# A change to a kernel

A Trainium2 kernel in Tile for eight cores. Each change is traced through the code before it is run; then its result is given, and at the end why.

## The inputs

From the reference program:

~~~python
kernel_name = 'mk_early_fusion_d1_tok_img1024_r4_4831ce'
~~~

The reference program's inputs, by name, type and shape, before any split over the cores:

~~~text
x: bfloat16 [16, 3, 96, 96]
txt: bfloat16 [16, 32, 256]
L0_tok_cls_token: bfloat16 [1, 1, 256]
L0_tok_cls_pos_embedding: bfloat16 [1, 1, 256]
L0_tok_ln1_g: bfloat16 [768]
L0_tok_ln1_b: bfloat16 [768]
L0_tok_W: bfloat16 [768, 256]
L0_tok_bias: bfloat16 [256]
L0_tok_ln2_g: bfloat16 [256]
L0_tok_ln2_b: bfloat16 [256]
L0_attn_wq: bfloat16 [256, 256]
L0_attn_wk: bfloat16 [256, 256]
L0_attn_wv: bfloat16 [256, 256]
L0_ffn_shared_up: bfloat16 [1, 256, 1024]
L0_ffn_shared_down: bfloat16 [1, 1024, 256]
L0_ffn_routed_up: bfloat16 [8, 256, 1024]
L0_ffn_routed_down: bfloat16 [8, 1024, 256]
L0_ffn_router_w: bfloat16 [256, 8]
~~~

## The kernel

This version passes the check below.

~~~python
import numpy as np
import ml_dtypes
from concourse import mybir
from concourse.libnrt import PhysicalAddress
from concourse.replica_groups import get_dma_mask_from_physical, logical_to_physical_core_id
BF = mybir.dt.bfloat16
F32 = mybir.dt.float32
F16 = mybir.dt.float16
ALU = mybir.AluOpType
ACT = mybir.ActivationFunctionType
AX = mybir.AxisListType
EPS = 1e-5
NP_, NT = 72, 66
NTOK = NP_ + NT
def input_shard_spec():
    s = ("core_a", "core_b", "hbm")
    return {"x": (s, None, None, None), "txt": (s, None, None)}
def _consts():
    bf = ml_dtypes.bfloat16
    ppos = np.tile(np.arange(1, 37), 2)
    tpos = np.concatenate([np.tile(np.arange(37, 69), 2), [0, 0]])
    pos = np.concatenate([ppos, tpos]).astype(np.float32)
    i = np.arange(128, dtype=np.float32)
    theta = np.power(np.float32(10000.0), -2.0 * (i - 1.0) / 256).astype(np.float32)
    ang = (pos[:, None] * theta[None, :]).astype(np.float32)
    cos, sin = np.cos(ang).T, np.sin(ang).T
    rope = (np.stack([cos, sin, -sin], 1) / 4.0).reshape(128, 414)
    yy, xx = np.meshgrid(np.arange(6), np.arange(6), indexing="ij")
    omega = np.arange(64, dtype=np.float32) / np.float32(63)
    omega = (1.0 / np.power(np.float32(10000.0), omega)).astype(np.float32)
    y = yy.reshape(-1)[:, None].astype(np.float32) * omega[None]
    x = xx.reshape(-1)[:, None].astype(np.float32) * omega[None]
    pe = np.concatenate([np.sin(x), np.cos(x), np.sin(y), np.cos(y)], 1).astype(np.float32)
    pe2 = np.concatenate([pe, pe], 0)
    pb = np.repeat([0, 1], 36)
    tb = np.concatenate([np.repeat([0, 1], 32), [0, 1]])
    bat = np.concatenate([pb, tb])
    cbb = np.zeros((72, 276), np.float32)
    for r in range(72):
        cbb[r, pb[r] * 69 + ppos[r]] = 1
    for r in range(66):
        cbb[r, 138 + tb[r] * 69 + tpos[r]] = 1
    return rope.astype(np.float16), pe2, cbb.astype(bf)
def kernel(tc, ins, outs):
    nc = tc.nc
    out = outs[0]
    rope_c, pe_c, cbb_c = _consts()
    pe_c = pe_c.astype(np.float16)
    pe_c = np.concatenate([pe_c, -pe_c.astype(np.float32).mean(1, keepdims=True)], 1).astype(np.float16)
    rope_d = nc.inline_tensor(rope_c, name="ropec")
    pe_d = nc.inline_tensor(pe_c, name="pec")
    cbb_d = nc.inline_tensor(cbb_c, name="cbbc")
    V, S, G, T = nc.vector, nc.scalar, nc.gpsimd, nc.tensor
    with tc.sbuf_pool(name="sb", bufs=1) as sb, tc.sbuf_pool(name="hid", bufs=5) as hp, \
            tc.psum_pool(name="ps", bufs=5) as ps, tc.psum_pool(name="pacc", bufs=1) as pacc:
        def bank(name, dt=F32):
            return ps.tile([128, 512 if dt == F32 else 1024], dt, name=name, tag="bank")
        with tc.manual_schedule():
            S.preload_act_table_set("abs_reciprocal_sqrt_and_small")
            XP = slice(64, 112)
            xs = sb.tile([112, 2, 6, 96], BF, name="xs")
            wsb = sb.tile([49, 16, 256], BF, name="wsb")
            idb = sb.tile([128, 128], BF, name="idb")
            msk = sb.tile([112, 16, 3], BF, name="msk")
            cbb = sb.tile([72, 276], BF, name="cbb")
            cf = sb.tile([128, 414], F16, name="cf")
            pe = sb.tile([NP_, 257], F16, name="pe")
            gst = sb.tile([112, 2, 48], BF, name="gst")
            tin = sb.tile([NT, 256], BF, name="tin")
            tps = sb.tile([NT, 256], BF, name="tps")
            wq = sb.tile([128, 2, 256], BF, name="wq")
            wk = sb.tile([128, 2, 256], BF, name="wk")
            wv = sb.tile([128, 2, 256], BF, name="wv")
            g2 = sb.tile([NP_, 256], BF, name="g2")
            b2 = sb.tile([NP_, 256], BF, name="b2")
            rwb = sb.tile([128, 2, 8], BF, name="rwb")
            lrow = sb.tile([100, 72], F16, name="lrow")
            x = ins["x"]
            wview = ins["L0_tok_W"].rearrange("(ph pw c) d -> c ph pw d", ph=16, pw=16, c=3)
            def ldx(e, b, c):
                e.dma_start(out=xs[64 + c * 16:80 + c * 16, b], in_=x[b, c].rearrange("(hp ph) w -> ph hp w", ph=16))
            def ldw(e, c):
                e.dma_start(out=wsb[c * 16:c * 16 + 16], in_=wview[c])
            SP = nc.sync
            def row1(ap):
                return ap.rearrange("(a d) -> a d", a=1)
            dum = sb.tile([128, 512], BF, name="dum")
            V.memset(dum[:], 0.0)
            def ldgb(e, k, nm):
                e.dma_start(out=gst[XP, k], in_=ins[nm].rearrange("(a p f) -> a p f", a=1, p=16).to_broadcast([3, 16, 48]))
            ldgb(G, 0, "L0_tok_ln1_g")
            V.memset(msk[XP], 0.0)
            V.memset(msk[64:80, :, 0], 1.0)
            V.memset(msk[64:96, :, 1], 1.0)
            V.memset(msk[64:80, :, 1], 0.0)
            V.memset(msk[96:112, :, 2], 1.0)
            ldx(G, 1, 2)
            ldw(G, 2)
            ldw(G, 1)
            G.dma_start(out=wsb[48:49, 15, :], in_=row1(ins["L0_tok_bias"]))
            for b, c in ((0, 0), (0, 1), (0, 2), (1, 0), (1, 1)):
                ldx(SP, b, c)
            ldw(SP, 0)
            ldgb(SP, 1, "L0_tok_ln1_b")
            SP.dma_start(out=tin[0:64], in_=ins["txt"].rearrange("b t d -> (b t) d"))
            G.dma_start(out=tin[64:66], in_=ins["L0_tok_cls_token"].rearrange("a b d -> (a b) d").to_broadcast([2, 256]))
            G.dma_start(out=tps[64:66], in_=ins["L0_tok_cls_pos_embedding"].rearrange("a b d -> (a b) d").to_broadcast([2, 256]))
            G.dma_start(out=b2[:], in_=row1(ins["L0_tok_ln2_b"]).to_broadcast([NP_, 256]))
            G.dma_start(out=pe[:], in_=pe_d[:])
            G.memset(idb[:], 0.0)
            G.affine_select(out=idb[:], in_=idb[:], compare_op=ALU.not_equal, fill=1.0, base=0, pattern=[[-1, 128]], channel_multiplier=1)
            G.memset(lrow[:], 0.0)
            G.tensor_copy(out=lrow[0:72], in_=idb[0:72, 0:72])
            G.dma_start(out=rwb[:], in_=ins["L0_ffn_router_w"].rearrange("(c p) e -> p c e", p=128))
            SP.dma_start(out=wq[:], in_=ins["L0_attn_wq"].rearrange("(p r) i -> p r i", r=2))
            SP.dma_start(out=wk[:], in_=ins["L0_attn_wk"].rearrange("(p r) i -> p r i", r=2))
            ups, dns = [], []
            srcs = [(ins["L0_ffn_shared_up"], ins["L0_ffn_shared_down"], 0)]
            srcs += [(ins["L0_ffn_routed_up"], ins["L0_ffn_routed_down"], e) for e in range(8)]
            for i in range(9):
                ups.append(sb.tile([128, 2, 1024], BF, name=f"u{i}"))
                dns.append(sb.tile([128, 8, 256], BF, name=f"d{i}"))
            def ldu(i):
                SP.dma_start(out=ups[i][:], in_=srcs[i][0][srcs[i][2]].rearrange("(c p) f -> p c f", p=128))
            def ldd(i):
                SP.dma_start(out=dns[i][:], in_=srcs[i][1][srcs[i][2]].rearrange("(p c) d -> p c d" if i else "(c p) d -> p c d", c=8))
            SP.dma_start(out=g2[:], in_=row1(ins["L0_tok_ln2_g"]).to_broadcast([NP_, 256]))
            SP.dma_start(out=wv[:], in_=ins["L0_attn_wv"].rearrange("(r p) i -> p r i", r=2))
            ldu(0)
            SP.dma_start(out=cf[:], in_=rope_d[:])
            SP.dma_start(out=cbb[:], in_=cbb_d[:])
            ldu(1)
            for i in range(2, 8):
                ldu(i)
                ldd(i - 2)
            ldd(6)
            ldu(8)
            ldd(7)
            for c0 in (0, 4):
                SP.dma_start(out=dns[8][:, c0:c0 + 4], in_=srcs[8][1][7].rearrange("(p c) d -> p c d", c=8)[:, c0:c0 + 4])
            ones = sb.tile([112, 4], BF, name="ones")
            V.memset(ones[:], 1.0)
            V.memset(xs[0:64], 0.0)
            xsq = sb.tile([112, 72, 16], BF, name="xsq")
            S.copy(out=xsq[0:64], in_=dum[0:64, 0:16].unsqueeze(1).to_broadcast([64, 72, 16]))
            oneh = sb.tile([100, 1], F16, name="oneh")
            V.memset(oneh[:], 0.0)
            V.memset(oneh[96:98], 1.0)
            V.memset(oneh[96:97], 0.0)
            eps_t = sb.tile([128, 1], F32, name="eps_t")
            V.memset(eps_t[:], EPS)
            mab = sb.tile([100, 2], F32, name="mab")
            V.memset(mab[96:100, 0:1], 0.0)
            V.memset(mab[96:97, 0:1], -1.0 / 768)
            V.memset(mab[96:100, 1:2], 1.0)
            V.memset(mab[96:97, 1:2], 0.0)
            xg = sb.tile([49, 16, 100], F16, name="xg")
            V.memset(xg[0:48, :, 72:96], 0.0)
            V.memset(xg[32:49, 15, :], 0.0)
            V.memset(xg[32:49, 15, 97:98], 1.0)
            y = [pacc.tile([128, 512], F32, name=f"y{dc}") for dc in range(2)]
            pfin = pacc.tile([128, 512], F32, name="pfin")
            def warm(k, src=None, n=128):
                a = dum if src is None else src
                for _ in range(k):
                    T.matmul(pfin[:, 0:n], lhsT=a[:, 0:128], rhs=a[:, 0:n], start=True, stop=True)
            warm(6, None, 512)
            pgb = y[1]
            gbs = sb.tile([112, 16], BF, name="gbs")
            xv = xs[:].rearrange("p b h (w q) -> p (b h w) q", q=16)
            pst = bank("pst")
            ps2 = bank("ps2")
            R = slice(96, 100)
            h = {}
            h["T"] = sb.tile([NT, 258], F16, name="hT")
            row = sb.tile([100, 6, 72], F32, name="row")
            gsel = sb.tile([112, 16, 3], BF, name="gsel")
            gv = gst[:].rearrange("p k (w c) -> p k w c", c=3)
            V.tensor_tensor(out=gsel[XP], in0=gv[XP, 0], in1=msk[XP], op=ALU.mult)
            with nc.allow_low_precision(reason="one of the three is not zero"):
                V.tensor_reduce(out=gbs[XP], in_=gsel[XP], axis=AX.X, op=ALU.add)
            V.tensor_copy(out=xg[0:48, :, 96], in_=gbs[XP])
            for b in range(2):
                bs = slice(b * 36, b * 36 + 36)
                V.tensor_tensor(out=xg[0:48, :, bs].rearrange("p q n -> p n q"), in0=xv[XP, bs, :],
                                in1=gbs[XP].unsqueeze(1).to_broadcast([48, 36, 16]), op=ALU.mult)
                S.activation(out=xsq[XP, bs, :], in_=xv[XP, bs, :], func=ACT.Square)
            for b in range(2):
                for dst, src in ((pst, xv), (ps2, xsq)):
                    for q in range(16):
                        T.matmul(dst[R, b * 36:b * 36 + 36], lhsT=ones[:], rhs=src[:, b * 36:b * 36 + 36, q], start=(q == 0), stop=(q == 15))
            S.activation(out=row[R, 1], in_=pst[R, 0:72], func=ACT.Square, scale=1.0 / 768)
            V.tensor_tensor(out=xg[0:48, :, 97:100], in0=gv[XP, 1], in1=msk[XP], op=ALU.mult)
            V.scalar_tensor_tensor(out=row[R, 2], in0=ps2[R, 0:72], scalar=1.0 / 768, in1=row[R, 1], op0=ALU.mult, op1=ALU.subtract)
            V.tensor_scalar(out=row[R, 0], in0=pst[R, 0:72], scalar1=mab[R, 0:1], scalar2=None, op0=ALU.mult)
            S.activation(out=row[R, 3], in_=row[R, 2], func=ACT.Abs_reciprocal_sqrt, bias=eps_t[R], scale=1.0)
            S.copy(out=h["T"][0:64, 0:256], in_=tin[0:64])
            cv = sb.tile([128, 385], BF, name="cv")
            G.memset(cv[:, 0:384], -1.0 / 256)
            G.memset(cv[:, 384:385], 1.0 / 256)
            G.tensor_scalar(out=cv[:, 128:256], in0=idb[:], scalar1=-1.0 / 256, scalar2=None, op0=ALU.add)
            badd = sb.tile([NP_, 256], F32, name="badd")
            G.tensor_tensor(out=badd[:], in0=b2[:], in1=pe[:, 0:256], op=ALU.add)
            rw = sb.tile([128, 2, 8], F32, name="rw")
            resb = sb.tile([69, 2, 256], F32, name="resb")
            idq = sb.tile([69, 69], BF, name="idq")
            h["P"] = sb.tile([NP_, 258], F16, name="hP")
            V.memset(h["T"][:, 256:257], 1.0)
            rope = cf[:, 0:414].rearrange("p (s n) -> p s n", s=3)
            rqk = sb.tile([128, 4, 2, 69], F16, name="rqk")
            vb_ = sb.tile([69, 2, 258], F16, name="vb_")
            V.memset(vb_[:, :, 257:258], 1.0)
            aTb = sb.tile([128, 2, 2, 69], F16, name="aTb")
            def bn(src, n, name):
                st = sb.tile([128, 6], F32, name="st_" + name)
                V.bn_stats(out=st[:n], in_=src)
                return st
            def ag(st, n, out_):
                V.bn_aggr(out=out_, in_=st[:n])
            def rst(n, name, var, bias=None, scale=1.0):
                r = sb.tile([128, 1], F32, name="rs_" + name)
                S.activation(out=r[:n], in_=var, func=ACT.Abs_reciprocal_sqrt,
                             bias=(eps_t[:n] if bias is None else bias), scale=scale)
                return r
            def tr_cen(pt, hx, n, rhs):
                for ic in range(2):
                    o = pt[:, ic * n:(ic + 1) * n]
                    T.matmul(o, lhsT=hx[:, ic * 128:(ic + 1) * 128], rhs=rhs, start=True, stop=False)
                    T.matmul(o, lhsT=hx[:, 257:258].to_broadcast([n, 128]), rhs=rhs, start=False, stop=True)
            def mm_qk(pq, n, cols, qk):
                w = wT["qk"[qk]]
                for s, r_ in enumerate((0, 1, 0)):
                    o = (qk * 3 + s) * n
                    for ic in range(2):
                        T.matmul(pq[:, o:o + n], lhsT=w[:, ic, r_, :], rhs=cols(ic), start=(ic == 0), stop=(ic == 1))
            def rope_mul(pq, n, tab, nm_, step):
                pqv = pq[:, 0:6 * n].rearrange("p (k s m) -> p k s m", k=2, s=3)
                t = sb.tile([128, 2, 2, n], F16, name=f"t{step}{nm_}")
                if step == 0:
                    V.tensor_tensor(out=t[:], in0=pqv[:, :, 0:2], op=ALU.mult,
                                    in1=tab[:, 0, :].unsqueeze(1).unsqueeze(1).to_broadcast([128, 2, 2, n]))
                else:
                    V.tensor_tensor(out=t[:], in0=pqv[:, :, 1:3], op=ALU.mult,
                                    in1=tab[:, 1:3, :].unsqueeze(1).to_broadcast([128, 2, 2, n]))
                return t[:].rearrange("p k s n -> p (k s) n")
            ptw, wT = {}, {}
            def tr_w(nm, w):
                ptw[nm] = bank("pt" + nm, BF)
                for ic in range(2):
                    for r in range(2):
                        T.transpose(ptw[nm][:, (ic * 2 + r) * 128:(ic * 2 + r + 1) * 128], w[:, r, ic * 128:(ic + 1) * 128], idb)
            def cp_w(nm):
                wT[nm] = sb.tile([128, 2, 2, 128], BF, name="wT" + nm)
                S.copy(out=wT[nm][:].rearrange("p a b c -> p (a b c)"), in_=ptw[nm][:, 0:512])
            nb = sb.tile([NP_, 4], F32, name="nb")
            jb = sb.tile([NP_, 256], BF, name="jb")
            pA = [bank("pA"), y[0]]
            kq = lambda q: 49 if q == 15 else 48
            for c in range(2):
                for q in range(16):
                    T.matmul(pA[c][:100, 0:128], lhsT=xg[0:kq(q), q, :], rhs=wsb[0:kq(q), q, c * 128:c * 128 + 128], start=(q == 0), stop=(q == 15))
            V.tensor_tensor(out=h["T"][64:66, 0:256], in0=tin[64:66], in1=tps[64:66], op=ALU.add)
            V.scalar_tensor_tensor(out=row[R, 4], in0=row[R, 2], scalar=EPS, in1=row[R, 3], op0=ALU.add, op1=ALU.mult)
            V.scalar_tensor_tensor(out=lrow[R], in0=row[R, 4], scalar=mab[R, 1:2], in1=row[R, 0], op0=ALU.mult, op1=ALU.add)
            mvT = sb.tile([NT, 2], F32, name="mvT")
            ag(bn(h["T"][:, 0:256], NT, "aT"), NT, mvT[:])
            uc = sb.tile([100, 256], F16, name="uc")
            ucs = sb.tile([100, 2], F16, name="ucs")
            with nc.allow_low_precision(reason="the sums stand beside the sixteen-bit rows they are sums of"):
                for c in range(2):
                    S.activation(out=uc[:, c * 128:c * 128 + 128], in_=pA[c][:100, 0:128], func=ACT.Copy, accum_out=ucs[:, c:c + 1])
                    if c == 0:
                        S.activation(out=jb[:], in_=b2[:], func=ACT.Copy, accum_out=nb[:, 0:1])
            rsT = rst(NT, "aT", mvT[:, 1:2])
            dgT = sb.tile([NT, NT], F16, name="dgT")
            S.activation(out=dgT[:], in_=idb[:NT, :NT], func=ACT.Copy, scale=rsT[:NT])
            pU, pU2 = bank("pU"), y[0]
            def ln2_half(c):
                T.matmul(pU[:72, c * 128:c * 128 + 128], lhsT=lrow[:], rhs=uc[:, c * 128:c * 128 + 128], start=True, stop=True)
            ln2_half(0)
            V.tensor_scalar(out=h["T"][:, 257:258], in0=mvT[:, 0:1], scalar1=-1.0, scalar2=None, op0=ALU.mult)
            tr_w("q", wq)
            ln2_half(1)
            for c in range(2):
                T.matmul(pU[:72, 256:257], lhsT=lrow[:], rhs=ucs[:, c:c + 1], start=(c == 0), stop=(c == 1))
            T.matmul(pU2[:72, 0:256], lhsT=lrow[:], rhs=uc[:], start=True, stop=True)
            T.matmul(pU2[:72, 256:257], lhsT=lrow[:], rhs=oneh[:], start=True, stop=True)
            yy = pU[:72, 0:256]
            tr_w("k", wk)
            pwv = bank("pwv")
            for ic in range(2):
                for r in range(2):
                    T.matmul(pwv[:, ic * 256:(ic + 1) * 256], lhsT=wv[:, r, ic * 128:(ic + 1) * 128],
                             rhs=cv[:, 128 - r * 128:384 - r * 128], start=(r == 0), stop=(r == 1))
            for ic in range(2):
                for r in range(2):
                    T.matmul(pgb[:, 300 + ic:301 + ic], lhsT=wv[:, r, ic * 128:(ic + 1) * 128], rhs=cv[:, 384:385],
                             start=(r == 0), stop=(r == 1))
            patT = bank("patT")
            tr_cen(patT, h["T"], NT, dgT[:])
            mng = sb.tile([72, 3], F32, name="mng")
            ssq = sb.tile([72, 1], F32, name="ssq")
            zz = sb.tile([NP_, 256], F32, name="zz")
            sqs = sb.tile([72, 256], BF, name="sqs")
            S.activation(out=mng[:, 2:3], in_=pU2[:72, 256:257], func=ACT.Square, scale=EPS ** 0.5)
            S.activation(out=sqs[:], in_=pU2[:72, 0:256], func=ACT.Square, accum_out=ssq[:])
            wT["q"] = sb.tile([128, 2, 2, 128], BF, name="wTq")
            V.tensor_copy(out=wT["q"][:].rearrange("p a b c -> p (a b c)"), in_=ptw["q"][:, 0:512])
            V.scalar_tensor_tensor(out=nb[:, 1:2], in0=nb[:, 0:1], scalar=-1.0 / 256, in1=pe[:, 256:257], op0=ALU.mult, op1=ALU.add)
            V.tensor_scalar(out=mng[:, 0:1], in0=pU[:72, 256:257], scalar1=-1.0 / 256, scalar2=None, op0=ALU.mult)
            V.scalar_tensor_tensor(out=mng[:, 1:2], in0=mng[:, 0:1], scalar=mng[:, 0:1], in1=mng[:, 2:3], op0=ALU.mult, op1=ALU.subtract)
            V.scalar_tensor_tensor(out=zz[:], in0=yy, scalar=mng[:, 0:1], in1=g2[:], op0=ALU.add, op1=ALU.mult, accum_out=nb[:, 2:3])
            rs2 = rst(72, "p2", ssq[:], mng[:, 1:2], -1.0 / 256)
            G.tensor_scalar(out=nb[:, 3:4], in0=nb[:, 2:3], scalar1=-1.0 / 256, scalar2=None, op0=ALU.mult)
            idf = sb.tile([128, 128], F32, name="idf")
            G.tensor_copy(out=idf[:], in_=idb[:])
            aTt = sb.tile([128, 2, NT], F16, name="aTt")
            S.copy(out=aTt[:].rearrange("p c n -> p (c n)"), in_=patT[:, 0:2 * NT])
            wvT = sb.tile([128, 2, 257], F16, name="wvT")
            S.copy(out=wvT[:, 0, 0:256], in_=pwv[:, 0:256])
            S.activation(out=h["P"][:, 257:258], in_=nb[:, 3:4], func=ACT.Identity, scale=rs2[:NP_], bias=nb[:, 1:2])
            smP = sb.tile([72, 4], F32, name="smP")
            wT["k"] = sb.tile([128, 2, 2, 128], BF, name="wTk")
            V.tensor_copy(out=wT["k"][:].rearrange("p a b c -> p (a b c)"), in_=ptw["k"][:, 0:512])
            V.scalar_tensor_tensor(out=h["P"][:, 0:256], in0=zz[:], scalar=rs2[:NP_], in1=badd[:], op0=ALU.mult, op1=ALU.add,
                                   accum_out=smP[:, 0:1])
            G.tensor_copy(out=aTb[:, :, :, 37:69], in_=aTt[:, :, 0:64].rearrange("p c (b t) -> p c b t", b=2))
            G.tensor_copy(out=aTb[:, :, :, 0], in_=aTt[:, :, 64:66])
            V.tensor_tensor(out=smP[:, 2:3], in0=smP[:, 0:1], in1=smP[:, 0:1], op=ALU.mult)
            V.tensor_scalar(out=smP[:, 3:4], in0=smP[:, 2:3], scalar1=-1.0 / 65536, scalar2=EPS, op0=ALU.mult, op1=ALU.add)
            sqs2 = sb.tile([72, 256], BF, name="sqs2")
            S.activation(out=sqs2[:], in_=h["P"][:, 0:256], func=ACT.Square, accum_out=smP[:, 1:2])
            warm(1, None, 512)
            pqT = bank("pqT")
            for qk in range(2):
                mm_qk(pqT, NT, lambda ic: aTt[:, ic, :], qk)
            patP = bank("patP")
            tr_cen(patP, h["P"], 72, idb[:72, :72])
            warm(1, None, 512)
            t0 = rope_mul(pqT, NT, rope[:, :, 72:138], "T", 0)
            t1 = rope_mul(pqT, NT, rope[:, :, 72:138], "T", 1)
            S.activation(out=h["P"][:, 256:257], in_=smP[:, 1:2], func=ACT.Abs_reciprocal_sqrt, bias=smP[:, 3:4], scale=1.0 / 256)
            S.copy(out=aTb[:, :, :, 1:37], in_=patP[:, 0:144].rearrange("p (c b t) -> p c b t", c=2, b=2))
            S.copy(out=wvT[:, 1, 0:256], in_=pwv[:, 256:512])
            S.copy(out=wvT[:, :, 256], in_=pgb[:, 300:302])
            S.preload_act_table_set("natural_log_exp_and_others")
            pqP = bank("pqP")
            prs = bank("prs")
            T.matmul(prs[:, 0:72], lhsT=h["P"][:, 256:257].to_broadcast([72, 128]), rhs=idb[:72, :72], start=True, stop=True)
            mm_qk(pqP, 72, lambda ic: aTb[:, ic, :, 1:37], 0)
            mm_qk(pqP, 72, lambda ic: aTb[:, ic, :, 1:37], 1)
            tab = sb.tile([128, 3, 72], F16, name="tab")
            V.tensor_tensor(out=tab[:], in0=rope[:, :, 0:72], in1=prs[:, 0:72].unsqueeze(1).to_broadcast([128, 3, 72]), op=ALU.mult)
            def rope_t(b):
                bs = slice(b * 32, b * 32 + 32)
                G.tensor_tensor(out=rqk[:, :, b, 37:69], in0=t0[:, :, bs], in1=t1[:, :, bs], op=ALU.add)
            rope_t(0)
            G.tensor_tensor(out=rqk[:, :, :, 0], in0=t0[:, :, 64:66], in1=t1[:, :, 64:66], op=ALU.add)
            rope_t(1)
            G.tensor_copy(out=rw[:], in_=rwb[:])
            G.tensor_scalar(out=idq[:], in0=idb[:69, :69], scalar1=1.0 / 64, scalar2=None, op0=ALU.mult)
            pqPv = pqP[:, 0:432].rearrange("p (k s m) -> p k s m", k=2, s=3)
            rp = sb.tile([128, 2, 2, 2, 2, 36], F16, name="rp")
            def rope_p(b, step):
                bs = slice(b * 36, b * 36 + 36)
                if step < 2:
                    tb_ = tab[:, 0:1, bs] if step == 0 else tab[:, 1:3, bs]
                    V.tensor_tensor(out=rp[:, b, step], in0=pqPv[:, :, step:step + 2, bs],
                                    in1=tb_.unsqueeze(1).to_broadcast([128, 2, 2, 36]), op=ALU.mult)
                else:
                    r_ = rp[:, b].rearrange("p z k s n -> p z (k s) n")
                    V.tensor_tensor(out=rqk[:, :, b, 1:37], in0=r_[:, 0], in1=r_[:, 1], op=ALU.add)
            for b, step in ((0, 0), (0, 1), (1, 0), (0, 2), (1, 1), (1, 2)):
                rope_p(b, step)
            hb = sb.tile([69, 2, 256], F32, name="hb")
            hm = sb.tile([69, 2, 2], F32, name="hm")
            for b in range(2):
                o = y[b][:69, 0:258]
                T.matmul(o, lhsT=cbb[:72, b * 69:b * 69 + 69], rhs=h["P"][:], start=True, stop=False)
                T.matmul(o, lhsT=cbb[:66, 138 + b * 69:207 + b * 69], rhs=h["T"][:], start=False, stop=True)
            pv = [bank("pv0"), bank("pv1")]
            for b in range(2):
                for ic in range(2):
                    T.matmul(pv[b][:69, 0:257], lhsT=aTb[:, ic, b, :], rhs=wvT[:, ic], start=(ic == 0), stop=(ic == 1))
            for b in range(2):
                S.copy(out=hm[:, b], in_=y[b][:69, 256:258])
            for b in range(2):
                S.activation(out=vb_[:, b, 0:257], in_=pv[b][:69, 0:257], func=ACT.Copy, scale=hm[:, b, 0:1])
            def center_h(b):
                if b == 1:
                    S.activation(out=hb[:, b], in_=y[b][:69, 0:256], func=ACT.Identity, bias=hm[:, b, 1:2], scale=1.0)
                else:
                    V.tensor_scalar(out=hb[:, b], in0=y[b][:69, 0:256], scalar1=hm[:, b, 1:2], scalar2=None, op0=ALU.add)
            pS, pT, nm, prT, ri, pO, h1, h1t, ph, rsb = ({} for _ in range(10))
            vr = sb.tile([69, 2, 2], F32, name="vr")
            sq0 = sb.tile([69, 256], BF, name="sq0")
            lnv = sb.tile([69, 2], F32, name="lnv")
            mean = sb.tile([69, 4], F32, name="mean")
            a2b = sb.tile([128, 2, NTOK], F16, name="a2b")
            def scores(b):
                pS[b] = bank(f"pS{b}")
                pT[b] = bank(f"pT{b}")
                for s in range(2):
                    T.matmul(pS[b][:69, 0:69], lhsT=rqk[:, s, b, :], rhs=rqk[:, 2 + s, b, :], start=(s == 0), stop=(s == 1))
                for s in range(2):
                    T.matmul(pT[b][:69, 0:69], lhsT=rqk[:, 2 + s, b, :], rhs=rqk[:, s, b, :], start=(s == 0), stop=False)
            def rmax(b):
                nm[b] = sb.tile([69, 1], BF, name=f"nm{b}")
                V.tensor_reduce(out=nm[b][:], in_=pS[b][:69, 0:69], axis=AX.X, op=ALU.max, negate=True)
            def sub_max(b):
                T.matmul(pT[b][:69, 0:69], lhsT=nm[b][:].to_broadcast([69, 69]), rhs=idb[:69, :69], start=False, stop=True)
            def expo(b):
                prT[b] = sb.tile([69, 69], F16, name=f"prT{b}")
                S.activation(out=prT[b][:], in_=pT[b][:69, 0:69], func=ACT.Exp)
            ep2 = sb.tile([69, 2], F32, name="ep2")
            def attend(b):
                pO[b] = bank(f"pO{b}")
                T.matmul(pO[b][:69, 0:258], lhsT=prT[b][:], rhs=vb_[:, b], start=True, stop=True)
            def post_h(b):
                h1[b] = sb.tile([69, 256], F32, name=f"h1{b}")
                V.scalar_tensor_tensor(out=h1[b][:], in0=hb[:, b], scalar=pO[b][:69, 257:258], in1=pO[b][:69, 0:256], op0=ALU.mult, op1=ALU.add)
            msw = sb.tile([69, 2, 2], F32, name="msw")
            def sum_row(b):
                V.tensor_copy(out=msw[:, b], in_=pO[b][:69, 256:258])
            def eps_row(b, sw):
                V.tensor_scalar(out=ep2[:, b:b + 1], in0=sw, scalar1=EPS / 4096, scalar2=sw, op0=ALU.mult, op1=ALU.mult)
            def recip(b):
                ri[b] = sb.tile([69, 1], F32, name=f"ri{b}")
                V.reciprocal(out=ri[b][:], in_=msw[:, b, 1:2])
                V.tensor_tensor(out=mean[:, b:b + 1], in0=msw[:, b, 0:1], in1=ri[b][:], op=ALU.mult)
            def tr_h(b):
                ph[b] = bank(f"ph{b}")
                for ic in range(2):
                    T.transpose(ph[b][:, ic * 69:(ic + 1) * 69], h1[b][:, ic * 128:(ic + 1) * 128], idf[:69, :69])
            def cp_h(b):
                h1t[b] = sb.tile([128, 2, 69], F32, name=f"h1t{b}")
                V.tensor_copy(out=h1t[b][:].rearrange("p c t -> p (c t)"), in_=ph[b][:, 0:138])
            def rstd(b, var, scale):
                rsb[b] = sb.tile([69, 1], F16, name=f"rsb{b}")
                S.activation(out=lnv[:, b:b + 1], in_=var, func=ACT.Ln, bias=ep2[:, b:b + 1], scale=scale)
                S.activation(out=rsb[b][:], in_=lnv[:, b:b + 1], func=ACT.Exp, scale=-0.5)
            def bc_rs(b):
                T.matmul(prb[:, b * 69:b * 69 + 69], lhsT=rsb[b][:].to_broadcast([69, 128]), rhs=idq[:], start=True, stop=True)
            def norm(b):
                V.tensor_tensor(out=a2b[:, :, b * 69:b * 69 + 69], in0=h1t[b][:],
                                in1=prb[:, b * 69:b * 69 + 69].unsqueeze(1).to_broadcast([128, 2, 69]), op=ALU.mult)
            def logits(b):
                for ic in range(2):
                    T.matmul(pl[:69, b * 8:b * 8 + 8], lhsT=h1t[b][:, ic, :], rhs=rw[:, ic, :], start=(ic == 0), stop=(ic == 1))
            scores(0)
            warm(1, None, 256)
            scores(1)
            rmax(0)
            sub_max(0)
            center_h(0)
            rmax(1)
            expo(0)
            center_h(1)
            warm(1, None, 256)
            sub_max(1)
            expo(1)
            attend(0)
            attend(1)
            warm(1, None, 256)
            post_h(0)
            warm(2, None, 512)
            tr_h(0)
            S.activation(out=sq0[:], in_=h1[0][:], func=ACT.Square, accum_out=vr[:, 0, 1:2])
            eps_row(0, pO[0][:69, 257:258])
            post_h(1)
            sum_row(1)
            sum_row(0)
            warm(1, None, 512)
            tr_h(1)
            rstd(0, vr[:, 0, 1:2], 1.0 / 256 / 4096)
            st1 = bn(h1[1][:], 69, "b1")
            cp_h(0)
            eps_row(1, msw[:, 1, 1:2])
            ag(st1, 69, vr[:, 1, :])
            rstd(1, vr[:, 1, 1:2], 1.0 / 4096)
            junk = sb.tile([128, 1], F32, name="junk")
            S.preload_act_table_set("gelu_and_others")
            pl = bank("pl")
            prb = bank("prb")
            bc_rs(0)
            warm(1, None, 512)
            logits(0)
            norm(0)
            cp_h(1)
            for b in range(2):
                recip(b)
            def residual():
                G.tensor_tensor(out=mean[:, 0:2], in0=mean[:, 0:2], in1=hm[:, :, 1], op=ALU.subtract)
                for b in range(2):
                    G.tensor_scalar(out=mean[:, 2 + b:3 + b], in0=rsb[b][:], scalar1=1.0 / 64, scalar2=ri[b][:], op0=ALU.mult, op1=ALU.add)
                for b in range(2):
                    G.tensor_scalar(out=resb[:, b], in0=h1[b][:], scalar1=mean[:, 2 + b:3 + b], scalar2=mean[:, b:b + 1],
                                    op0=ALU.mult, op1=ALU.add)
            gat = sb.tile([69, 2, 8], F16, name="gat")
            def router():
                lg = pl[:69, 0:16].rearrange("p (g e) -> p g e", g=2)
                rhalf = sb.tile([69, 2], F32, name="rhalf")
                for b in range(2):
                    V.tensor_scalar(out=rhalf[:, b:b + 1], in0=rsb[b][:], scalar1=0.5 / 64, scalar2=None, op0=ALU.mult)
                m8 = sb.tile([69, 2, 8], F32, name="m8")
                for gi in range(2):
                    V.max(out=m8[:, gi, :], in_=lg[:, gi, :])
                wk_ = sb.tile([69, 6, 2, 8], F32, name="wk_")
                dl, th, mg, ex, rc = (wk_[:, i] for i in range(5))
                V.tensor_tensor(out=dl, in0=lg, in1=m8[:, :, 0:1].to_broadcast([69, 2, 8]), op=ALU.subtract)
                for gi in range(2):
                    S.activation(out=th[:, gi, :], in_=dl[:, gi, :], func=ACT.Tanh, scale=rhalf[:, gi:gi + 1])
                V.tensor_tensor(out=mg, in0=lg, in1=m8[:, :, 1:2].to_broadcast([69, 2, 8]), op=ALU.is_ge)
                V.tensor_scalar(out=rc, in0=th, scalar1=-1.0, scalar2=1.0, op0=ALU.mult, op1=ALU.add)
                V.reciprocal(out=rc, in_=rc)
                V.scalar_tensor_tensor(out=ex, in0=th, scalar=1.0, in1=rc, op0=ALU.add, op1=ALU.mult)
                es = sb.tile([69, 2], F32, name="es")
                V.tensor_reduce(out=es[:], in_=ex, axis=AX.X, op=ALU.add)
                V.tensor_tensor(out=ex, in0=ex, in1=mg, op=ALU.mult)
                V.reciprocal(out=es[:], in_=es[:])
                V.tensor_tensor(out=gat[:], in0=ex, in1=es[:].unsqueeze(2).to_broadcast([69, 2, 8]), op=ALU.mult)
            gb = sb.tile([128, 8, NTOK], F16, name="gb")
            def gate_bcast():
                for e0 in (0, 3, 6):
                    ne = min(3, 8 - e0)
                    pg = bank("pg")
                    for e in range(ne):
                        for b in range(2):
                            T.matmul(pg[:, e * NTOK + b * 69:e * NTOK + b * 69 + 69], lhsT=gat[:, b, e0 + e:e0 + e + 1].to_broadcast([69, 128]),
                                     rhs=idb[:69, :69], start=True, stop=True)
                    (S.copy if e0 == 3 else V.tensor_copy)(out=gb[:, e0:e0 + ne].rearrange("p a b -> p (a b)"), in_=pg[:, 0:ne * NTOK])
            hids = {}
            pb = {}
            def ucol(i, ic, f):
                return ups[i][:, ic, f * 128:(f + 1) * 128] if i == 0 else ups[i][:, ic, f:1024:8]
            def up_mm(f0, i, c0, c1, fs=(0, 1, 2)):
                for f in fs[:8 - f0]:
                    for ic in range(2):
                        T.matmul(pb[f0][:, f * NTOK + c0:f * NTOK + c1], lhsT=ucol(i, ic, f0 + f), rhs=a2b[:, ic, c0:c1],
                                 start=(ic == 0), stop=(ic == 1))
            def gelu(i, f0):
                nf = min(3, 8 - f0)
                S.activation(out=hids[i][:, f0:f0 + nf, :].rearrange("p a b -> p (a b)"), in_=pb[f0][:, 0:nf * NTOK], func=ACT.Gelu)
            def up(i):
                hids[i] = hp.tile([128, 8, NTOK], F16, name="hid")
                for f0 in (0, 3, 6):
                    pb[f0] = bank("pb")
                    up_mm(f0, i, 0, NTOK)
                    gelu(i, f0)
            def gate_mul(i):
                for f0 in (0, 3, 6):
                    nf = min(3, 8 - f0)
                    hv = hids[i][:, f0:f0 + nf, :]
                    V.tensor_tensor(out=hv, in0=hv, in1=gb[:, i - 1, :].unsqueeze(1).to_broadcast([128, nf, NTOK]), op=ALU.mult)
            yacc = {(0, 0): y[0][:, 0:69], (0, 1): y[0][:, 69:138], (1, 0): y[1][:, 0:69], (1, 1): pfin[:, 0:69]}
            def down_mm(i, b, dc, f):
                T.matmul(yacc[b, dc], lhsT=dns[i][:, f, dc * 128:(dc + 1) * 128], rhs=hids[i][:, f, b * 69:b * 69 + 69],
                         start=(i == 0 and f == 0 and (b, dc) != (0, 1)), stop=((i, f) == (8, 3) and (b, dc) != (0, 0)))
            def down(i):
                for dc in range(2):
                    for f in range(8):
                        for b in range(2):
                            down_mm(i, b, dc, f)
            def down_part(i, b, dc, fs=range(8)):
                for f in fs:
                    down_mm(i, b, dc, f)
            hids[0] = hp.tile([128, 8, NTOK], F16, name="hid")
            for f0 in (0, 3, 6):
                pb[f0] = bank("pb")
                if f0 == 3:
                    up_mm(f0, 0, 0, 69, (0, 1))
                    bc_rs(1)
                    norm(1)
                    up_mm(f0, 0, 0, 69, (2,))
                else:
                    up_mm(f0, 0, 0, 69)
            logits(1)
            for f0 in (0, 3, 6):
                up_mm(f0, 0, 69, NTOK)
                gelu(0, f0)
                if f0 == 3:
                    router()
            up(1)
            residual()
            up(2)
            down(0)
            gate_bcast()
            up(3)
            for i in range(1, 6):
                gate_mul(i)
                down(i)
                if i + 3 <= 7:
                    up(i + 3)
            gate_mul(6)
            gate_mul(7)
            for dc in range(2):
                for b in range(2):
                    down_part(6, b, dc)
                if dc == 0:
                    up(8)
            gate_mul(8)
            ysb = sb.tile([128, 2, 138], F16, name="ysb")
            fin = [sb.tile([69, 256], BF, name=f"fin{b}") for b in range(2)]
            every = [sb.tile([69, 8, 256], BF, name=f"every{b}") for b in range(2)]
            for b in range(2):
                G.memset(every[b][:], 0.0)
            pf = [bank(f"pf{k}") for k in range(4)]
            def tr_out(b, dc, first):
                T.matmul(pf[2 * b + dc][:69, 0:128], lhsT=ysb[:, b, dc * 69:dc * 69 + 69], rhs=idb[:], start=first, stop=not first)
            def direct(b, dc, first):
                for f in range(4, 8):
                    T.matmul(pf[2 * b + dc][:69, 0:128], lhsT=hids[8][:, f, b * 69:b * 69 + 69], rhs=dns[8][:, f, dc * 128:dc * 128 + 128],
                             start=(first and f == 4), stop=(not first and f == 7))
            def add_out(b, dc):
                cs = slice(dc * 128, dc * 128 + 128)
                V.tensor_tensor(out=fin[b][:, cs], in0=pf[2 * b + dc][:69, 0:128], in1=resb[:, b, cs], op=ALU.add)
            half = range(4)
            for dc in range(2):
                down_part(7, 0, dc)
            for dc in range(2):
                down_part(8, 0, dc, half)
            S.copy(out=ysb[:, 0, :], in_=y[0][:, 0:138])
            down_part(7, 1, 1)
            down_part(8, 1, 1, half)
            S.copy(out=ysb[:, 1, 69:138], in_=yacc[1, 1])
            for dc in range(2):
                direct(0, dc, True)
                tr_out(0, dc, False)
                add_out(0, dc)
            down_part(7, 1, 0)
            down_part(8, 1, 0, half)
            S.copy(out=ysb[:, 1, 0:69], in_=yacc[1, 0])
            tr_out(1, 1, True)
            direct(1, 1, False)
            add_out(1, 1)
            direct(1, 0, True)
            tr_out(1, 0, False)
            add_out(1, 0)
        cuts = [(0, 0, 69), (1, 0, 36), (1, 36, 69)]
        with tc.collective(replica_groups=[list(range(8))], shared_outs=[every[0][:], every[1][:]], sems=3) as cc:
            for arm in tc.SwitchCoreId([mybir.EngineType.Pool], n=256):
                me = arm.logical % 8
                src = logical_to_physical_core_id(arm.logical, arm.node_id_4, trn_type="TRN2")
                dst = logical_to_physical_core_id(arm.logical - me, arm.node_id_4, trn_type="TRN2")
                pa = PhysicalAddress.from_phys(dst, node_id=arm.node_id_4)
                mask = get_dma_mask_from_physical(src, dst)
                if me:
                    for k, (b, p0, p1) in enumerate(cuts):
                        cc.remote_dma(every[b][p0:p1, me], fin[b][p0:p1], remote_sem=cc.sems[k], pid=pa.pnc, routing_id=pa.rid,
                                      dma_engine_mask=mask)
                else:
                    cc.wait_entry_barrier(synchronizes=[every[0][:], every[1][:]])
                    n_in = 0
                    for r in range(1, 8):
                        p = logical_to_physical_core_id(arm.logical + r, arm.node_id_4, trn_type="TRN2")
                        n_in += bin(get_dma_mask_from_physical(p, dst)).count("1")
                    for k, (b, p0, p1) in enumerate(cuts):
                        cc.wait_inc(cc.sems[k], n_in, acquire=[every[b][p0:p1]])
        ov = out.rearrange("(r b) t d -> b t r d", b=2)
        for b in range(2):
            (S if b else SP).dma_start(out=ov[b, :, 0], in_=fin[b][:])
        for b, p0, p1 in cuts:
            SP.dma_start(out=ov[b, p0:p1, 1:8], in_=every[b][p0:p1, 1:8])
~~~

## The check

Each version is built for the chip and then run in the instruction-level simulator with its race detector on. The run must end, and the outputs must be finite and agree with the reference within bounds. A version can fail by a data race, a semaphore race, a deadlock, NaN or inf, wrong values, a read of memory that it has not written, or a refusal by the build. The simulator fills memory that was never written with NaN and refuses most reads of bytes that still belong to an earlier tile. Tile gives a tile its slot at its first write; tiles of one tag take their slots in the order in which the code first writes them, while other ready work may be reordered; a deadlock over slots is found when the kernel is built.

## Change 1, to the kernel above

~~~diff
--- before.py
+++ after.py
@@ -136,8 +136,8 @@
             ldd(6)
             ldu(8)
             ldd(7)
-            for c0 in (0, 4):
-                SP.dma_start(out=dns[8][:, c0:c0 + 4], in_=srcs[8][1][7].rearrange("(p c) d -> p c d", c=8)[:, c0:c0 + 4])
+            for c0, c1 in ((0, 4), (4, 6), (6, 8)):
+                SP.dma_start(out=dns[8][:, c0:c1], in_=srcs[8][1][7].rearrange("(p c) d -> p c d", c=8)[:, c0:c1])
             ones = sb.tile([112, 4], BF, name="ones")
             V.memset(ones[:], 1.0)
             V.memset(xs[0:64], 0.0)
@@ -273,7 +273,6 @@
                         S.activation(out=jb[:], in_=b2[:], func=ACT.Copy, accum_out=nb[:, 0:1])
             rsT = rst(NT, "aT", mvT[:, 1:2])
             dgT = sb.tile([NT, NT], F16, name="dgT")
-            S.activation(out=dgT[:], in_=idb[:NT, :NT], func=ACT.Copy, scale=rsT[:NT])
             pU, pU2 = bank("pU"), y[0]
             def ln2_half(c):
                 T.matmul(pU[:72, c * 128:c * 128 + 128], lhsT=lrow[:], rhs=uc[:, c * 128:c * 128 + 128], start=True, stop=True)
@@ -306,6 +305,7 @@
             S.activation(out=sqs[:], in_=pU2[:72, 0:256], func=ACT.Square, accum_out=ssq[:])
             wT["q"] = sb.tile([128, 2, 2, 128], BF, name="wTq")
             V.tensor_copy(out=wT["q"][:].rearrange("p a b c -> p (a b c)"), in_=ptw["q"][:, 0:512])
+            V.tensor_scalar(out=dgT[:], in0=idb[:NT, :NT], scalar1=rsT[:NT], scalar2=None, op0=ALU.mult)
             V.scalar_tensor_tensor(out=nb[:, 1:2], in0=nb[:, 0:1], scalar=-1.0 / 256, in1=pe[:, 256:257], op0=ALU.mult, op1=ALU.add)
             V.tensor_scalar(out=mng[:, 0:1], in0=pU[:72, 256:257], scalar1=-1.0 / 256, scalar2=None, op0=ALU.mult)
             V.scalar_tensor_tensor(out=mng[:, 1:2], in0=mng[:, 0:1], scalar=mng[:, 0:1], in1=mng[:, 2:3], op0=ALU.mult, op1=ALU.subtract)
@@ -607,8 +607,8 @@
             pf = [bank(f"pf{k}") for k in range(4)]
             def tr_out(b, dc, first):
                 T.matmul(pf[2 * b + dc][:69, 0:128], lhsT=ysb[:, b, dc * 69:dc * 69 + 69], rhs=idb[:], start=first, stop=not first)
-            def direct(b, dc, first):
-                for f in range(4, 8):
+            def direct(b, dc, first, fs=range(4, 8)):
+                for f in fs:
                     T.matmul(pf[2 * b + dc][:69, 0:128], lhsT=hids[8][:, f, b * 69:b * 69 + 69], rhs=dns[8][:, f, dc * 128:dc * 128 + 128],
                              start=(first and f == 4), stop=(not first and f == 7))
             def add_out(b, dc):
@@ -624,7 +624,9 @@
             down_part(8, 1, 1, half)
             S.copy(out=ysb[:, 1, 69:138], in_=yacc[1, 1])
             for dc in range(2):
-                direct(0, dc, True)
+                direct(0, dc, True, (4, 5))
+            for dc in range(2):
+                direct(0, dc, True, (6, 7))
                 tr_out(0, dc, False)
                 add_out(0, dc)
             down_part(7, 1, 0)
~~~

### Trace

1. The hunks, in order.
   - Hunk 1: the load of `dns[8]` columns 4:8 is split into two DMAs, (4,6) and (6,8), on `SP`; columns 0:4 are unchanged.
   - Hunk 2: the line `S.activation(out=dgT[:], in_=idb[:NT, :NT], func=ACT.Copy, scale=rsT[:NT])` is removed; `dgT` is an SBUF tile [66, 66] F16.
   - Hunk 3: `V.tensor_scalar(out=dgT[:], in0=idb[:NT, :NT], scalar1=rsT[:NT], ...)` is added after the copy into `wT["q"]`.
   - Hunk 4: `direct` gets a parameter `fs=range(4, 8)`.
   - Hunk 5: the calls of `direct(0, dc, True)` are split into f in (4, 5) for both dc, then f in (6, 7) followed by `tr_out` and `add_out`.

2. Hunk 1: do the three DMAs cover `dns[8]`? The old trips were c0=0 with 0:4 and c0=4 with 4:8. The new trips are 0:4, 4:6 and 6:8. The union is 0:8 with no overlap. Source and destination use the same slice of an 8-wide axis: the source is `"(p c) d -> p c d"` with p=128 and c=8, so a two-column trip is [128, 2, 256] on both sides. `dns[8]` is read by `down_mm` at f 0 to 3 and by `direct` at f 4 to 7, each inside one DMA's piece. Tile derives the waits from the tile accesses. The dtype is unchanged, so this plain copy is legal from SP. Closed.

3. Hunks 4 and 5: are the accumulation groups intact? `start=(first and f == 4)` and `stop=(not first and f == 7)` are unchanged. For b=0:
   - dc=0, f=4 sets start in `pf[0]`; f=5 adds.
   - dc=1, f=4 sets start in `pf[1]`; f=5 adds.
   - dc=0, f=6 and 7 add in `pf[0]`, then `tr_out(0, 0, False)` has start=False and stop=True, then `add_out` reads.
   - dc=1 follows in the same way on `pf[1]`.

   Two groups are now open together. Could the second start clear the first one's bits? The Trainium skill's page on PSUM states that a first matmul clears written-bits over its own 2 KiB bank and the quadrants it writes. `pf[0]` and `pf[1]` are separate tiles made by `bank`, each 512 F32 = 2048 bytes, with tag "bank" and bufs=5, so they stand in different banks. Each start clears only its own bank.

4. Slots in hunk 5: the first writes of the four `pf` tiles used to come in the order pf[0], pf[1], pf[3], pf[2]. In the new code pf[0] gets its first write at `direct(0, 0, True, (4, 5))`, pf[1] at the next trip, then pf[3] by `tr_out(1, 1, True)` and pf[2] by `direct(1, 0, True)`. The order is the same. Four tiles on five slots need at most the release of the `pb` tiles of `up(8)` and earlier, whose reader is `gelu`. `gelu(8, ...)` runs before `gate_mul(8)`, and nothing there waits for `pf`. No cycle arises. The remaining `direct(1, 1, False)` and `direct(1, 0, True)` use the default range 4 to 7, as in the old loop.

5. Hunk 3, operand legality: `V.tensor_scalar` reads `idb` [66, 66] BF in SBUF and `rsT[:NT]`, a [66, 1] F32 pointer scalar in SBUF, and writes F16 in SBUF. All start at partition 0. The value is identity times rsT, the same as an ACTIVATE Copy with that scale. The arithmetic is equal and legal.

6. Hunks 2 and 3, position: who writes `dgT` before its first read? The only reader is the call
   `tr_cen(patT, h["T"], NT, dgT[:])`,
   whose body is `T.matmul(o, lhsT=hx[:, ic * 128:(ic + 1) * 128], rhs=rhs, start=True, stop=False)` and a second matmul with the same `rhs`. That makes four matmuls, two for ic=0 and two for ic=1, all reading `dgT[0:66, 0:66]`.

   The printed order after hunk 2 is: `dgT = sb.tile(...)`; `pU`, `pU2`; `ln2_half(0)`; the write of `h["T"][:, 257:258]`; `tr_w("q", wq)`; `ln2_half(1)`; the `ucs` matmuls; the `pU2` matmuls; `tr_w("k", wk)`; the `pwv` and `pgb` matmuls; `patT = bank("patT")`; `tr_cen(patT, h["T"], NT, dgT[:])`. Only after that come the tiles `mng`, `ssq`, `zz`, `sqs`; two `S.activation` calls; the copy into `wT["q"]`; and then the new `V.tensor_scalar(out=dgT[:], ...)`.

   So the write stands after the read in the code.

7. Could the write still be taken to come first? Dependencies are tracked as the instructions are traced: a read takes its edge from earlier writes of the tile. At the four matmuls `dgT` has no earlier write, since the removed activation was the only one. The later VectorE write gets an edge the other way: it must follow the matmuls that read the old bytes. Reordering of ready work cannot turn that edge round. `dgT` is a distinct name in the pool `sb` with bufs=1, so no previous iteration leaves contents under that tile, and no loop returns to this line.

8. What do the matmuls see? `dgT` gets its slot only at its first write, so at `tr_cen` it has either no slot or bytes that nothing has written. Those bytes hold NaN in the simulator. It is a read of never-written memory on every schedule. If it went on, `patT` would be spoiled, then `aTt`, `aTb` and `pqT`. That NaN comes later than the read itself.

9. Other effects of the move: `rsT` is written by `rst(...)` before either place, so its read is sound. `patT` itself is still first written between `pwv` and `pqT`, so the slot order of the tag "bank" stays. Nothing else in hunk 3 reads late.

10. Weighing: hunks 1, 4 and 5 close. The move of the `dgT` write below `tr_cen` makes four TensorE reads of a tile that has no writer before them, certain on any schedule. The forecast is a failure by a read of memory never written; a refusal by the builder over the slotless tile is the lesser alternative, and NaN further on would be its consequence.

Verdict before the run: it reads memory that it has not written, or goes out of bounds (chance of passing: 3 in 100).

### Result

The version read memory that it had not written, or went out of bounds.

~~~text
concourse.bass_interp.WorkerFailure: Worker process crashed during simulation: 1 (exit code 1), 2 (exit code 1), 3 (exit code 1), 4 (exit code 1), 5 (exit code 1), 6 (exit code 1), 7 (exit code 1), 8 (exit code 1)
Worker 1 raised RuntimeError: Attempt to read data for sbuf tensor dgT_377 (id: 68) accessed memory that's uninitialized
(The other workers' errors are in this exception's `raised`, and on stderr.)
~~~

## Trying a fix

Steps 6 to 8 found this fault. The sbuf tensor dgT_377 (id 68) in worker 1's message is the [66, 66] tile `dgT`, read uninitialized by `tr_cen`. The VectorE write must stand after `rsT` and before `tr_cen`; the other reads of the change are already covered.

~~~diff
--- before.py
+++ after.py
@@ -296,4 +296,5 @@
                     T.matmul(pgb[:, 300 + ic:301 + ic], lhsT=wv[:, r, ic * 128:(ic + 1) * 128], rhs=cv[:, 384:385],
                              start=(r == 0), stop=(r == 1))
+            V.tensor_scalar(out=dgT[:], in0=idb[:NT, :NT], scalar1=rsT[:NT], scalar2=None, op0=ALU.mult)
             patT = bank("patT")
             tr_cen(patT, h["T"], NT, dgT[:])
@@ -306,5 +307,4 @@
             wT["q"] = sb.tile([128, 2, 2, 128], BF, name="wTq")
             V.tensor_copy(out=wT["q"][:].rearrange("p a b c -> p (a b c)"), in_=ptw["q"][:, 0:512])
-            V.tensor_scalar(out=dgT[:], in0=idb[:NT, :NT], scalar1=rsT[:NT], scalar2=None, op0=ALU.mult)
             V.scalar_tensor_tensor(out=nb[:, 1:2], in0=nb[:, 0:1], scalar=-1.0 / 256, in1=pe[:, 256:257], op0=ALU.mult, op1=ALU.add)
             V.tensor_scalar(out=mng[:, 0:1], in0=pU[:72, 256:257], scalar1=-1.0 / 256, scalar2=None, op0=ALU.mult)
~~~

The four matmuls of `tr_cen` now have a writer of `dgT` before them, still on VectorE. It waits only for `rsT` and `idb`, neither of which depends on `patT`, so no cycle arises. No tile is added and the slot order of tag `bank` stays. The remaining risk is a second fault hidden by the early stop, in the split `direct` groups or the split loads; their starts, stops and ranges add up, so a pass is likely. Chance of passing: 95 in 100.

The patched version passed the check.

The patched version passed, so `dgT` is written before `tr_cen`, and nothing hidden behind the early stop showed; it was not run on a chip. The patch cures the fault. It gives up only the place of the write after the copy into `wT["q"]`. The forecast's "It waits only for `rsT` and `idb`" holds for data alone: the write also queues behind earlier VectorE work. The split load and `direct` groups passed together, untested alone.

## Why change 1 failed

The rule that decides the case comes from how Tile tracks accesses: a read depends only on writes traced before it, and a write traced later can only be ordered behind that read. Before the change the ScalarE activation stood above `tr_cen` in the code, and its edge to the matmuls protected them.

A chip (not run) would be harmed too: the matmuls would multiply `h["T"]` by whatever those SBUF bytes held, and `patT`, `aTt` and the later q, k and v values would be wrong, perhaps without an error.

The trace in hindsight. The forecast was right, and by the real cause. Steps 6 to 8 decided it. The recount agrees: `range(2)` times two matmuls gives four reads of `dgT`, each 66 by 66.

The result settles the doubt in step 10 about a refusal by the builder: the kernel was built and the simulator objected. The hunks that split the `dns[8]` load and `direct` are kept in the patched version, so its pass agrees with steps 2 to 4, including the judgement of slot release in step 4.

To carry over. When a change moves the write that first fills a tile, on the same engine or to another, find the first read in code order of the bytes it fills and check that the write still stands above it.
